# A change to a kernel

A Trainium2 kernel in Tile for eight cores. Each change is traced through the code before it is run; then its result is given, and at the end why.

## The inputs

From the reference program:

~~~python
kernel_name = 'mk_flamingo_gated_d1_seqx_r4_69a3da'
~~~

The reference program's inputs, by name, type and shape, before any split over the cores:

~~~text
x: bfloat16 [8, 256, 1024]
ctx_4096: bfloat16 [8, 256, 1024]
g_xattn: bfloat16 [1]
g_ffn: bfloat16 [1]
L0_xattn_Wt: bfloat16 [256, 256]
L0_xattn_Wp: bfloat16 [256, 256]
L0_xattn_Wg: bfloat16 [256, 256]
L0_xattn_Wz: bfloat16 [256, 32]
L0_xattn_gn_w: bfloat16 [256]
L0_xattn_gn_b: bfloat16 [256]
L0_ffn_A_w: bfloat16 [512, 1024]
L0_ffn_B_w: bfloat16 [1024, 512]
L0_ffn_Wq_w: bfloat16 [16, 1024]
L0_ffn_keys: bfloat16 [64, 16]
~~~

## The kernel

This version passes the check below. Parts that the changes do not touch are left out, as marked.

~~~python
import concourse.bass as bass
from concourse import mybir
from concourse.libnrt import PhysicalAddress, get_dma_mask_from_physical, logical_to_physical_core_id
FP32 = mybir.dt.float32
BF16 = mybir.dt.bfloat16
ACT = mybir.ActivationFunctionType
ALU = mybir.AluOpType
ET = mybir.EngineType
# ... lines 9 to 34 stand in the diff
        "x": (AX, None, None),
        "ctx_4096": (AX, None, None),
        "L0_ffn_A_w": (AX, None),
        "L0_ffn_B_w": (AX, None),
    }
def kernel(tc, ins, outs):
    nc = tc.nc
    out = outs[0]
    x_d = ins["x"][0]
    c_d = ins["ctx_4096"][0]
    v, s, g, te = nc.vector, nc.scalar, nc.gpsimd, nc.tensor
    HS = [slice(0, H), slice(H, D)]
    with tc.sbuf_pool(name="cst", bufs=1) as cp, tc.psum_pool(name="pa", bufs=7) as pa, tc.psum_pool(
        name="pw", bufs=1
    ) as pw:
        def ps(name, dt=FP32):
            return pa.tile([P, 512 if dt == FP32 else 1024], dt, name=name, tag="a")
        def sb(name, shape, dt=FP32):
            return cp.tile(shape, dt, name=name)
        def flat(t):
            return t.rearrange("p a b -> p (a b)")
        x_s = sb("x_s", [P, 2, D], BF16)
        c_s = sb("c_s", [P, 2, D], BF16)
        wt_n = sb("wt_n", [P, 2, C], BF16)
        wz_n = sb("wz_n", [P, 2, 32], BF16)
        wp_n = sb("wp_n", [P, 2, C], BF16)
        wg_n = sb("wg_n", [P, 2, C], BF16)
        a_n = sb("a_n", [80, D], BF16)
        amn = sb("amn", [80, 1])
        amb = sb("amb", [80, P], BF16)
        b_n = sb("b_n", [P, N], BF16)
# ... lines 66 to 73 stand in the diff
        wu = sb("wu", [P, H], BF16)
        ident = sb("ident", [P, P], BF16)
        identf = sb("identf", [P, P])
        grp = sb("grp", [P, P])
        dum = sb("dum", [P, 2])
# ... lines 79 to 94 stand in the diff
            g.memset(identf[:], 0.0)
            g.affine_select(out=identf[:], in_=identf[:], compare_op=ALU.not_equal, fill=1.0, base=0,
                            pattern=[[-1, P]], channel_multiplier=1)
            g.tensor_copy(out=ident[:], in_=identf[:])
            with nc.allow_non_contiguous_dma(reason="tiny"):
                g.dma_start(out=gts[:, 0:1], in_=ins["g_xattn"][:].partition_broadcast(P))
# ... lines 101 to 106 stand in the diff
            v.memset(keys_n[:, 0:64], 0.0)
            v.memset(grp[:], 0.0)
            for i in range(4):
                v.memset(grp[32 * i : 32 * i + 32, 32 * i : 32 * i + 32], 1.0 / 32.0)
            v.memset(cT[:, :, C : C + 1], 0.25)
            tiles = {}
            ops = {}
            def op(f):
                ops[f.__name__] = f
                return f
            def ev(name, dst, src):
                (s.copy if name in ON_ACT else v.tensor_copy)(out=dst, in_=src)
            def rpow(dst, src):
                g.tensor_tensor(out=dst, in0=src, in1=mhalf[:, 0 : dst.shape[1]], op=ALU.pow)
            def new(name, dt=FP32):
                tiles[name] = ps(name, dt)
                return tiles[name]
            def transp(name, n, src, rows=P, width=P):
                pt = new(name, BF16)
                for j in range(n):
                    te.transpose(pt[:, j * width : j * width + width], src(j), ident[0:width, 0:width])
                return pt
            def oct(pt):
                return pt[:].rearrange("p (a b) -> p a b", a=8)
            warm_t = pw.tile([P, H], FP32, name="warm_t", tag="w")
            def fill(n):
                for i in range(n):
                    te.matmul(warm_t[:], lhsT=wu[:, 0:P], rhs=wu[:], start=True, stop=True)
            def small(name, shape, dt=FP32):
                if name not in tiles:
                    tiles[name] = sb(name, shape, dt)
                return tiles[name]
            x1 = sb("x1", [P, 2, D], BF16)
# ... lines 140 to 155 stand in the diff
            def wzt():
                transp("wzt", 2, lambda j: wzb[:, j, :])
            @op
            def wzte():
                s.activation(out=flat(wzT[:]), in_=tiles["wzt"][:, 0:256], func=ACT.Copy, scale=32.0)
            @op
            def wc():
                pt = new("wc")
                for ct in range(2):
                    for ot in range(2):
                        te.matmul(pt[:, ct * C + ot * P : ct * C + ot * P + P],
                                  lhsT=wt_n[:, ot, ct * P : ct * P + P], rhs=wzT[:, ot, :], start=True, stop=True)
            @op
            def wce():
                ev("wce", flat(wcT_[:]), tiles["wc"][:])
            @op
            def wpp():
                transp("wpp", 4, lambda j: wp_n[:, j % 2, (j // 2) * P : (j // 2) * P + P])
            @op
            def wpTe():
                ev("wpTe", flat(wpT_[:]), tiles["wpp"][:, 0:512])
            @op
            def asum():
                if "asum" in ON_ACT:
                    s.activation(out=flat(x1[:])[0:80, 0:D], in_=a_n[:], func=ACT.Copy, scale=1.0 / D, accum_out=amn[:])
                else:
                    v.tensor_scalar(out=flat(x1[:])[0:80, 0:D], in0=a_n[:], scalar1=1.0 / D, scalar2=0.0, op0=ALU.mult,
                                    op1=ALU.add, accum_out=amn[:])
            @op
            def ac():
                v.tensor_scalar(out=amb[:], in0=wu[0:80, 0:P], scalar1=amn[:], scalar2=None, op0=ALU.subtract)
            @op
            def aS():
                pt = new("aS")
                for j in range(8):
                    te.matmul(pt[:, j * 64 : j * 64 + 64], lhsT=a_n[0:64, j * P : j * P + P], rhs=ident[0:64, 0:64],
                              start=True, stop=False)
                    te.matmul(pt[:, j * 64 : j * 64 + 64], lhsT=amb[0:64, :], rhs=ident[0:64, 0:64], start=False,
# ... lines 194 to 200 stand in the diff
                te.transpose(pt[0:80, 0:E], keys_n[:], ident[0:E, 0:E])
            @op
# ... lines 203 to 247 stand in the diff
                cc.wait_inc(cc.sems[-2], 16, acquire=[a_r[:]])
            @op
            def bS():
                transp("bS", 4, lambda j: b_n[:, j * P : j * P + P])
            @op
            def bSe():
                ev("bSe", flat(b_m[:]), tiles["bS"][:, 0:512])
            @op
            def bc3():
                cc.remote_dma_broadcast_einops(b_r[:].rearrange("p r a b -> p r (a b)"), flat(b_m[:]),
                                               remote_sem=cc.sems[-1], repeat="R p f -> S p R f")
                cc.wait_inc(cc.sems[-1], 16, acquire=[b_r[:]])
            def wcT(ct, t):
                return wcT_[:, ct, t * P : t * P + P]
            def wpT(ct, t):
                return wpT_[:, ct, t * P : t * P + P]
            wgT = sb("wgT", [P, 2, C], BF16)
            @op
            def wgp():
                transp("wgp", 4, lambda j: wg_n[:, j % 2, (j // 2) * P : (j // 2) * P + P])
            @op
            def wgTe():
                ev("wgTe", flat(wgT[:]), tiles["wgp"][:, 0:512])
            tg = sb("tg", [P, 2])
# ... lines 272 to 275 left out
            rx = sb("rx", [P, 2])
# ... lines 277 to 281 left out
            def tgop():
                s.activation(out=tg[:], in_=gts[:], func=ACT.Tanh)
            @op
            def S():
                pt = new("S")
                for t in range(2):
                    for dt in range(8):
                        te.matmul(pt[:, t : t + 1], lhsT=cT[:, dt, t * P : t * P + P], rhs=cT[:, dt, C : C + 1],
                                  start=(dt == 0), stop=(dt == 7))
            @op
            def Sse():
                v.tensor_scalar(out=cmn[:], in0=tiles["S"][:, 0:2], scalar1=4.0 / D, scalar2=None, op0=ALU.mult)
                v.tensor_copy(out=Ss[:], in_=tiles["S"][:, 0:2])
            @op
            def SSg():
                g.tensor_copy(out=SS[:, :, 0], in_=Ss[:])
                g.tensor_tensor(out=SS[:, :, 1], in0=Ss[:], in1=SS[:, :, 0], op=ALU.subtract)
            @op
# ... lines 300 to 313 stand in the diff
            @op
            def summ():
                pt = new("G")
                for k in range(2):
                    for t in range(2):
                        for ct in range(2):
                            te.matmul(pt[:, 4 * k + 2 * t : 4 * k + 2 * t + 2],
                                      lhsT=wcT(ct, t) if k else wgT[:, ct, t * P : t * P + P],
                                      rhs=SS[:, ct, :], start=(ct == 0), stop=(ct == 1))
            @op
            def suma():
                v.tensor_copy(out=flat(Gs[:]), in_=tiles["G"][:, 0:8])
            @op
            def sumb():
                v.tensor_tensor(out=G1[:], in0=Gs[:, :, 0], in1=Gs[:, :, 1], op=ALU.add)
            @op
            def sumc():
                v.tensor_scalar(out=ust[:, :, 0], in0=G1[:, 2:4], scalar1=4.0 / D, scalar2=None, op0=ALU.mult)
            at = sb("at", [P, 2])
            na = sb("na", [P, 2])
            junk = sb("junk", [P, C], BF16)
            gwh = sb("gwh", [P, 2])
            rc0 = sb("rc0", [P, 2])
            dmu = sb("dmu", [P, 2])
            sc = sb("sc", [P, 2])
            ck = sb("ck", [P, 2])
            @op
            def gates():
# ... lines 342 to 344 left out
            def gates2():
                v.tensor_scalar(out=rc0[:], in0=gnwb[:, 1, :], scalar1=tg[:, 0:1], scalar2=None, op0=ALU.mult)
                v.tensor_scalar(out=tf[:], in0=tg[:, 1:2], scalar1=2.0, scalar2=None, op0=ALU.mult)
            sq = sb("sq", [P, D], BF16)
            var = sb("var", [P, 2, 2])
            vsum = sb("vsum", [P, 2])
            r2 = sb("r2", [P, 2])
            def per_tile(t):
                tsl = slice(t * P, t * P + P)
                T = str(t)
                x1T = sb("x1T" + T, [P, 8, P], BF16)
                zg = sb("zg" + T, [P, N], BF16)
                zT = sb("zT" + T, [P, 4, P], BF16)
                y = sb("y" + T, [P, D], BF16)
                tiles["y" + T] = y
# ... lines 360 to 366 stand in the diff
                rs = sb("rs" + T, [P, 1])
                m8 = sb("m8" + T, [P, 16])
# ... lines 369 to 374 stand in the diff
                def o(name):
                    def deco(fn):
                        ops[name] = fn
                        return fn
                    return deco
                @o("xTp" + T)
                def _():
                    transp("xTp" + T, 8, lambda j: x_s[:, t, j * P : j * P + P])
                @o("cTp" + T)
                def _():
                    transp("cTp" + T, 8, lambda j: c_s[:, t, j * P : j * P + P])
                def half_ops(h):
                    k = T + str(h)
                    d4 = slice(4 * h, 4 * h + 4)
                    def quad(pt):
                        return pt[:, HS[h]].rearrange("p (a b) -> p a b", a=4)
                    @o("xT" + k + "e")
                    def _():
                        ev("xT" + k + "e", xT[:, d4, tsl], quad(tiles["xTp" + T]))
                    @o("cT" + k + "e")
                    def _():
                        ev("cT" + k + "e", cT[:, d4, tsl], quad(tiles["cTp" + T]))
                    @o("M" + k)
                    def _():
                        pt = new("M" + T) if h == 0 else tiles["M" + T]
                        for dt in range(4 * h, 4 * h + 4):
                            te.matmul(pt[:, 0 : C + 1], lhsT=xT[:, dt, tsl], rhs=cT[:, dt, :], start=(dt == 0),
                                      stop=(dt == 7))
# ... lines 403 to 405 left out
                def _():
                    for h in range(2):
                        v.bn_stats(out=xbn[:, t, 6 * h : 6 * h + 6], in_=x_s[:, t, HS[h]])
                @o("ag" + T)
                def _():
                    v.bn_aggr(out=xmv[:, t, :], in_=xbn[:, t, :])
                    v.tensor_scalar(out=xve[:, t : t + 1], in0=xmv[:, t, 1:2], scalar1=1e-5, scalar2=None,
                                    op0=ALU.add)
                @o("rx" + T)
                def _():
                    rpow(rx[:, t : t + 1], xve[:, t : t + 1])
                def h_ops(h):
                    @o("hc" + T + str(h))
                    def _():
                        hch, ch, xh = hc[:, t, HS[h]], c_s[:, t, HS[h]], x_s[:, t, HS[h]]
                        if "hc" + T + str(h) in ON_POOL:
                            g.tensor_tensor(out=hch, in0=ch, in1=tg[:, 0:1].to_broadcast([P, H]), op=ALU.mult)
                            g.tensor_tensor(out=hch, in0=hch, in1=xh, op=ALU.add)
                        else:
                            v.scalar_tensor_tensor(out=hch, in0=ch, scalar=tg[:, 0:1], in1=xh, op0=ALU.mult,
                                                   op1=ALU.add)
# ... lines 427 to 429 left out
                def _():
                    src = tiles["M" + T][:, 0 : C + 1]
                    if "mh" + T in ON_ACT:
                        s.activation(out=mh[:, t, :], in_=src, func=ACT.Identity, scale=rx[:, t : t + 1])
                    else:
                        v.tensor_scalar(out=mh[:, t, :], in0=src, scalar1=rx[:, t : t + 1], scalar2=None,
                                        op0=ALU.mult)
                def u_ops(h):
                    k = T + str(h)
                    @o("u" + k)
                    def _():
                        pt = new("u" + k)
                        for ct in range(2):
                            te.matmul(pt[:], lhsT=wcT(ct, t), rhs=c_s[:, ct, HS[h]], start=(ct == 0), stop=(ct == 1))
                    @o("usq" + k)
# ... lines 445 to 502 stand in the diff
                                           op0=ALU.mult, op1=ALU.mult, accum_out=at[:, t : t + 1])
                @o("na" + T)
                def _():
                    v.scalar_tensor_tensor(out=na[:, t : t + 1], in0=tiles["T1" + T][:, C : C + 1],
                                           scalar=G1[:, t : t + 1], in1=at[:, t : t + 1], op0=ALU.mult,
                                           op1=ALU.subtract)
                @o("gu" + T)
                def _():
                    pt = new("gp" + T)
                    te.matmul(pt[:, 0:3], lhsT=grp[:], rhs=ust[:, t, :], start=True, stop=True)
                @o("gva" + T)
                def _():
                    v.tensor_scalar(out=gjk[:], in0=tiles["gp" + T][:, 1:3], scalar1=1.0, scalar2=0.0, op0=ALU.mult,
                                    op1=ALU.add, accum_out=gus[:, 1:2])
                @o("gvb" + T)
                def _():
                    v.tensor_copy(out=gus[:, 0:1], in_=tiles["gp" + T][:, 0:1])
                @o("gvc" + T)
                def _():
                    v.scalar_tensor_tensor(out=gvr[:], in0=gus[:, 0:1], scalar=gus[:, 0:1], in1=gus[:, 1:2],
                                           op0=ALU.mult, op1=ALU.subtract)
                @o("gvd" + T)
                def _():
# ... lines 526 to 534 stand in the diff
                @o("sab" + T)
                def _():
                    v.tensor_tensor(out=aw[:], in0=ga_(), in1=gwh[:, t : t + 1], op=ALU.mult)
                @o("sac" + T)
                def _():
                    v.tensor_scalar(out=av[:], in0=av[:], scalar1=ga_(), scalar2=1e-5, op0=ALU.mult, op1=ALU.add)
                @o("rs" + T)
                def _():
                    rpow(rs[:], av[:])
                @o("sb" + T)
                def _():
                    v.tensor_tensor(out=sc[:, t : t + 1], in0=aw[:], in1=rs[:], op=ALU.mult)
                @o("rwa" + T)
                def _():
                    v.tensor_scalar(out=dmu[:, t : t + 1], in0=gus[:, 0:1], scalar1=sc[:, t : t + 1], scalar2=-1.0,
                                    op0=ALU.mult, op1=ALU.mult)
# ... lines 551 to 609 stand in the diff
                @o("vs" + T)
                def _():
                    v.scalar_tensor_tensor(out=vst, in0=var[:, t, 0:1], scalar=1e-5, in1=var[:, t, 1:2], op0=ALU.add,
                                           op1=ALU.add)
                @o("r2" + T)
                def _():
# ... lines 616 to 625 stand in the diff
                    v.max(out=m8[:, 8:16], in_=s1[:])
# ... lines 627 to 642 stand in the diff
                @o("f" + T)
                def _():
                    v.tensor_tensor(out=f[:], in0=f[:], in1=rt[:], op=ALU.mult)
                def g_ops(h):
                    k = T + str(h)
                    zsl, esl = slice(h * C, h * C + C), slice(h * 32, h * 32 + 32)
                    @o("zg" + k)
                    def _():
# ... lines 651 to 665 stand in the diff
                            pt = tiles["o" + k] if k == "00" or j else new("o" + k)
                            for nt in range(2 * j, 2 * j + 2):
                                te.matmul(pt[:], lhsT=zT[:, nt, :], rhs=b_r[:, 4 * h : 4 * h + 4, nt, :],
                                          start=(k != "00" and nt == 0), stop=(nt == 3))
                    o_part(0)
                    o_part(1)
                    if k == "00":
                        @o("res" + k)
                        def _():
                            te.matmul(new("o" + k)[:], lhsT=ident[:], rhs=x1[:, t, HS[h]], start=True, stop=False)
                    else:
                        @o("y" + k)
                        def _():
                            v.scalar_tensor_tensor(out=y[:, HS[h]], in0=tiles["o" + k][:], scalar=ck[:, t : t + 1],
                                                   in1=x1[:, t, HS[h]], op0=ALU.add, op1=ALU.add)
                    def y_part(j):
                        name = "y" + k + str(j)
                        cols = slice(h * H + j * C, h * H + j * C + C)
                        src = slice(j * C, j * C + C)
                        @o(name)
                        def _():
                            if name in ON_ACT:
                                s.activation(out=y[:, cols], in_=tiles["o" + k][:, src], func=ACT.Identity,
                                             bias=ck[:, t : t + 1])
                            else:
                                v.tensor_scalar(out=y[:, cols], in0=tiles["o" + k][:, src],
                                                scalar1=ck[:, t : t + 1], scalar2=None, op0=ALU.add)
                    if k == "00":
                        y_part(0)
                        y_part(1)
                g_ops(0)
                g_ops(1)
            per_tile(0)
# ... lines 699 to 706 stand in the diff
                    root = PhysicalAddress.from_phys(
# ... lines 708 to 728 stand in the diff
~~~

## The check

Each version is built for the chip and then run in the instruction-level simulator with its race detector on. The run must end, and the outputs must be finite and agree with the reference within bounds. A version can fail by a data race, a semaphore race, a deadlock, NaN or inf, wrong values, a read of memory that it has not written, or a refusal by the build. The simulator fills memory that was never written with NaN and refuses most reads of bytes that still belong to an earlier tile. Tile gives a tile its slot at its first write; tiles of one tag take their slots in the order in which the code first writes them, while other ready work may be reordered; a deadlock over slots is found when the kernel is built.

## Change 1, to the kernel above

~~~diff
--- before.py
+++ after.py
@@ -9,26 +9,24 @@
 P = 128
 C, D, N, E, R = 256, 1024, 512, 64, 8
 H = 512
-CHUNKS = [(0, 0, 512), (0, 512, 1024), (1, 0, 512), (1, 512, 1024)]
 AX = ("core_a", "core_b", "hbm")
 ORDER = """
-fill.5 bn0 xTp0 xTp1 xT01e bn1 xT00e cTp0 xT10e ag0 cTp1 cT00e wzbg xT11e cT10e fill.1 wpp ag1 rx0 cT01e M10
-cT11e tgop rx1 wpTe kt wzt S kte hc01 wzte wgp asum M00 Sse gates wc wgTe SSg M11 gates2 wce hc10 hc00 M01 mh1
-u01 hh0 mh0 ac summ u00 uh01 usq01 T10 uh00 hmg usq00 suma sumb RR sumc at0 gu0 RRe na0 aS gvb0 gva0 gvc0 ga0
-aSe gvd0 crx coh0 coa0 saa0 cod0 sab0 sac0 coc0 bc2 coe0 cob0 rs0 cof0 u10 cRe xRe hc11 sb0 She u11 usq10 x101
-T11 vsa0 x103 usq11 vsb0 x100 x102 Su gu1 at1 Sue xq00 vsc0 bS gvb1 na1 xq00e r20 gva1 xq03 spx0 ga1 gvc1 bSe
-mx0 gvd1 xq01 mr0 xq02 saa1 z00 xq01e my0 bc3 sac1 xq02e ms0 sab1 rs1 rt0 z01 xq03e mk0 sm0 z02 ex0 sb1 x110
-res00 rc0 bma1 z030 f0 x111 xq10 z031 zg00 xq10e xq11 zg01 xq11e zq00 z10 rwa0 bmb1 zq00e x112 var10 zq01 x113
-o000 zq01e spx1 var11 xq12 mx1 o001 mr1 rwb0 xq12e o010 vs1 y001 y000 r21 xq13 my1 o011 ms1 xq13e g0 mk1 rwa1
-z11 sm1 y01 ex1 z12 rc1 rt1 g1 z130 f1 rwb1 z131 zg10 zg11 fill.1 zq10 zq10e zq11 zq11e o100 o101 o110 y10
-o111 g2 y11 g3
+fill.5 wzbg wzt wzte bn0 xTp0 xTp1 xT01e ag0 bn1 cTp0 xT10e cTp1 tgop cT00e hc00 wc cT01e cT10e cT11e wgp wpp
+xT00e xT11e S ag1 wpTe wgTe M00 wce asum M10 rx0 Sse M01 gates hc01 rx1 M11 mh0 hmg u00 mh1 ml0 SSg u01 gates2
+usq00 hc10 ac ml1 summ T1h0 usq01 suma kt T1l0 sumb sumc kte aS at0 gu0 na0 qk aSe gvb0 ga0 gva0 qke T1h1 gvc0
+sab0 u11 bc2 gvd0 saa0 sac0 T1l1 usq11 u10 rs0 at1 hc11 bS sb0 usq10 na1 x100 ga1 bSe gu1 x101 xq00 gva1
+xq00e1 gvb1 bma0 xq01 gvc1 xq00e0 bc3 bmb0 gvd1 var01 xq01e1 xq01e0 saa1 fill.1 sp00 sp01 sac1 var00 rwa0 z000
+sab1 rs1 mx0 mr0 z010 sm0 my0 vs0 sb1 ms0 z001 r20 x110 res00 x111 ex0 xq10 z011 ge0 xq10e1 rt0 xq10e0 rc0
+xq11 bma1 f0 zg00 z100 xq11e0 xq11e1 bmb1 zg01 zq00 var11 sp10 sp11 zq00e zq01 rwb0 rwa1 mx1 o000 var10 zq01e
+sm1 mr1 o001 vs1 o010 r21 y001 y000 o011 my1 g0 ex1 ms1 rt1 z110 y01 z101 ge1 rwb1 z111 rc1 f1 zg10 zg11
+fill.1 zq10 zq10e zq11 zq11e o100 o101 o110 y10 o111 y11 g1
 """.split()
 ON_ACT = set("""
-RRe Sue aSe asum bSe cRe cT00e cT01e mh1 wce wpTe xT00e xT01e xT10e xT11e xq00e xq01e xq02e xq03e xq10e xq11e
-xq12e xq13e y000 zq00e zq11e
+aSe asum bSe cT00e cT10e kte mh0 mh1 wpTe xT01e xT10e xT11e xq00e0 xq00e1 xq10e0 xq10e1 xq11e0 xq11e1 y001
+zq11e
 """.split())
 ON_POOL = set("""
-hc10 hc11
+hc00 hc10 hc11
 """.split())
 def input_shard_spec():
     return {
@@ -66,8 +64,9 @@
         gnwb = sb("gnwb", [P, 2, 2], BF16)
         gts = sb("gts", [P, 2], BF16)
         keys_n = sb("keys_n", [E, 80], BF16)
-        a_m = sb("a_m", [P, 512], BF16)
-        a_r = sb("a_r", [P, 8, 512], BF16)
+        a_m = sb("a_m", [P, 576], BF16)
+        a_r = sb("a_r", [P, 8, 576], BF16)
+        wq_n = sb("wq_n", [80, P], BF16)
         b_m = sb("b_m", [P, 4, P], BF16)
         b_r = sb("b_r", [P, 8, 4, P], BF16)
         recv = sb("recv", [P, 8, 2, D], BF16)
@@ -79,16 +78,20 @@
         mhalf = sb("mhalf", [P, 2])
         xT = sb("xT", [P, 8, C], BF16)
         cT = sb("cT", [P, 8, C + 1], BF16)
-        with tc.collective(replica_groups=[list(range(8))], shared_outs=[a_r[:], b_r[:], recv[:]], sems=4 * len(CHUNKS) + 2) as cc, tc.manual_schedule():
+        with tc.collective(replica_groups=[list(range(8))], shared_outs=[a_r[:], b_r[:], recv[:]], sems=18) as cc, tc.manual_schedule():
             dma = nc.sync.dma_start
-            for t in range(2):
-                dma(out=x_s[:, t, :], in_=x_d[t * P : (t + 1) * P, :])
-            for t in range(2):
-                dma(out=c_s[:, t, :], in_=c_d[t * P : (t + 1) * P, :])
-            for dst, nm in ((wz_n, "Wz"), (wt_n, "Wt"), (wp_n, "Wp"), (wg_n, "Wg")):
+            def load(dst, nm):
                 dma(out=dst[:], in_=ins["L0_xattn_" + nm][:].rearrange("(t p) c -> p t c", p=P))
+            load(wz_n, "Wz")
+            load(wt_n, "Wt")
+            for dst, src in ((x_s, x_d), (c_s, c_d)):
+                for t in range(2):
+                    dma(out=dst[:, t, :], in_=src[t * P : (t + 1) * P, :])
+            load(wp_n, "Wp")
+            load(wg_n, "Wg")
             dma(out=a_n[0:64, :], in_=ins["L0_ffn_A_w"][:])
             dma(out=b_n[:], in_=ins["L0_ffn_B_w"][:])
+            pid = g.partition_id()
             v.memset(wu[:], 0.0)
             v.memset(dum[:], 0.0)
             s.activation(out=dum[:], in_=dum[:], func=ACT.Exp)
@@ -101,6 +104,7 @@
                 g.dma_start(out=gts[:, 1:2], in_=ins["g_ffn"][:].partition_broadcast(P))
                 g.dma_start(out=keys_n[:, 64:80], in_=ins["L0_ffn_keys"][:])
                 g.dma_start(out=a_n[64:80, :], in_=ins["L0_ffn_Wq_w"][:])
+                g.dma_start(out=wq_n[64:80, :], in_=ins["L0_ffn_Wq_w"][:, bass.ds(pid * P, P)])
                 g.dma_start(out=gnwb[:, 0, :], in_=ins["L0_xattn_gn_w"][:].rearrange("(t p) -> p t", p=P))
                 g.dma_start(out=gnwb[:, 1, :], in_=ins["L0_xattn_gn_b"][:].rearrange("(t p) -> p t", p=P))
             v.memset(mhalf[:], -0.5)
@@ -140,16 +144,12 @@
             wzb = sb("wzb", [P, 2, P], BF16)
             wzT = sb("wzT", [P, 2, P], BF16)
             wcT_ = sb("wcT_", [P, 2, C], BF16)
-            wpT_ = sb("wpT_", [P, 2, C])
+            wpT_ = sb("wpT_", [P, 2, C], BF16)
             keysT = sb("keysT", [80, E], BF16)
-            wR = sb("wR", [P, 8, E], BF16)
-            cRs = sb("cRs", [P, 2, E], BF16)
-            Sh = sb("Sh", [P, 2, E])
-            Sus = sb("Sus", [P, 2, E])
             @op
             def wzbg():
                 for ot in range(2):
-                    g.tensor_tensor(out=wzb[:, ot, :].rearrange("p (a b) -> p a b", a=4),
+                    v.tensor_tensor(out=wzb[:, ot, :].rearrange("p (a b) -> p a b", a=4),
                                     in0=grp[:].rearrange("p (a b) -> p a b", a=4),
                                     in1=wz_n[:, ot, :].unsqueeze(1).to_broadcast([P, 4, 32]), op=ALU.mult)
             @op
@@ -194,7 +194,7 @@
                               stop=True)
             @op
             def aSe():
-                ev("aSe", a_m[:], tiles["aS"][:, 0:512])
+                ev("aSe", a_m[:, 0:512], tiles["aS"][:, 0:512])
             @op
             def kt():
                 pt = new("kt", BF16)
@@ -203,45 +203,13 @@
             def kte():
                 ev("kte", keysT[64:80, :], tiles["kt"][64:80, 0:E])
             @op
-            def RR():
-                pt = new("RR")
-                for dt in range(8):
-                    te.matmul(pt[:, dt * E : dt * E + E], lhsT=a_n[64:80, dt * P : dt * P + P], rhs=keysT[64:80, :],
-                              start=True, stop=False)
-                    te.matmul(pt[:, dt * E : dt * E + E], lhsT=amb[64:80, :], rhs=keysT[64:80, :], start=False,
-                              stop=True)
-            @op
-            def RRe():
-                ev("RRe", flat(wR[:]), tiles["RR"][:])
-            @op
-            def crx():
-                pt = new("cx")
-                for k, src in enumerate((cT, xT)):
-                    for t in range(2):
-                        o_ = (2 * k + t) * E
-                        for dt in range(8):
-                            te.matmul(pt[:, o_ : o_ + E], lhsT=src[:, dt, t * P : t * P + P], rhs=wR[:, dt, :],
-                                      start=(dt == 0), stop=(dt == 7))
-            @op
-            def cRe():
-                ev("cRe", flat(cRs[:]), tiles["cx"][:, 0 : 2 * E])
-            @op
-            def xRe():
-                v.tensor_copy(out=flat(Sh[:]), in_=tiles["cx"][:, 2 * E : 4 * E])
-            @op
-            def She():
-                v.scalar_tensor_tensor(out=flat(Sh[:]), in0=tiles["cx"][:, 0 : 2 * E], scalar=tg[:, 0:1],
-                                       in1=flat(Sh[:]), op0=ALU.mult, op1=ALU.add)
-            @op
-            def Su():
-                pt = new("Su")
-                for t in range(2):
-                    for ct in range(2):
-                        te.matmul(pt[:, t * E : t * E + E], lhsT=wcT(ct, t), rhs=cRs[:, ct, :], start=(ct == 0),
-                                  stop=(ct == 1))
-            @op
-            def Sue():
-                ev("Sue", flat(Sus[:]), tiles["Su"][:, 0 : 2 * E])
+            def qk():
+                pt = new("qk")
+                te.matmul(pt[:, 0:E], lhsT=wq_n[64:80, :], rhs=keysT[64:80, :], start=True, stop=False)
+                te.matmul(pt[:, 0:E], lhsT=amb[64:80, :], rhs=keysT[64:80, :], start=False, stop=True)
+            @op
+            def qke():
+                ev("qke", a_m[:, 512:576], tiles["qk"][:, 0:E])
             @op
             def bc2():
                 cc.remote_dma_broadcast_einops(a_r[:], a_m[:], remote_sem=cc.sems[-2], repeat="R p f -> S p R f")
@@ -300,14 +268,11 @@
             def hmg():
                 g.tensor_scalar(out=hm[:], in0=cmn[:], scalar1=tg[:, 0:1], scalar2=None, op0=ALU.mult)
                 g.tensor_tensor(out=hm[:], in0=hm[:], in1=xmv[:, :, 0], op=ALU.add)
-            mh = sb("mh", [P, 2, C + 1])
+            mh = sb("mh", [P, 2, C + 1], BF16)
+            ml = sb("ml", [P, 2, C + 1], BF16)
             hc = sb("hc", [P, 2, D], BF16)
             ujk = sb("ujk", [P, H], BF16)
-            ujk2 = sb("ujk2", [P, H], BF16)
             ust = sb("ust", [P, 2, 3])
-            uh = sb("uh", [P, 2])
-            hh = sb("hh", [P, 1])
-            co = sb("co", [P, 4])
             nb = sb("nb", [P, 2])
             Gs = sb("Gs", [P, 4, 2])
             G1 = sb("G1", [P, 4])
@@ -360,7 +325,6 @@
                 gus = sb("gus" + T, [P, 2])
                 gvr = sb("gvr" + T, [P, 1])
                 gjk = sb("gjk" + T, [P, 2])
-                sp = sb("sp" + T, [P, E])
                 rt = sb("rt" + T, [P, 1])
                 av = sb("av" + T, [P, 1])
                 aw = sb("aw" + T, [P, 1])
@@ -369,6 +333,7 @@
                 s1 = sb("s1" + T, [P, E])
                 s2 = sb("s2" + T, [P, E])
                 ex = sb("ex" + T, [P, E])
+                sm = sb("sm" + T, [P, E])
                 ge = sb("ge" + T, [P, E])
                 ss = sb("ss" + T, [P, 1])
                 f = sb("f" + T, [P, 1])
@@ -445,58 +410,56 @@
                     def _():
                         s.activation(out=ujk[:], in_=tiles["u" + k][:], func=ACT.Square, scale=1.0 / 32.0,
                                      accum_out=ust[:, t, 1 + h : 2 + h])
-                    @o("uh" + k)
-                    def _():
-                        v.scalar_tensor_tensor(out=ujk2[:], in0=tiles["u" + k][:], scalar=2.0 / D,
-                                               in1=hc[:, t, HS[h]], op0=ALU.mult, op1=ALU.mult,
-                                               accum_out=uh[:, h : h + 1])
-                def q_ops(q):
-                    k = T + str(q)
-                    h = q // 2
-                    cols = slice(q * C, q * C + C)
-                    d2 = (2 * q, 2 * q + 1)
                     @o("x1" + k)
                     def _():
-                        v.scalar_tensor_tensor(out=x1[:, t, cols],
-                                               in0=tiles["u" + T + str(h)][:, (q % 2) * C : (q % 2) * C + C],
-                                               scalar=sc[:, t : t + 1], in1=hc[:, t, cols], op0=ALU.mult,
-                                               op1=ALU.add)
+                        v.scalar_tensor_tensor(out=x1[:, t, HS[h]], in0=tiles["u" + k][:], scalar=sc[:, t : t + 1],
+                                               in1=hc[:, t, HS[h]], op0=ALU.mult, op1=ALU.add)
                     @o("xq" + k)
                     def _():
-                        pt = new("xq" + T, BF16) if q == 0 else tiles["xq" + T]
-                        for j in d2:
-                            te.transpose(pt[:, j * P : j * P + P], x1[:, t, j * P : j * P + P], ident[:])
+                        transp("xq" + k, 4, lambda j: x1[:, t, (4 * h + j) * P : (4 * h + j) * P + P])
+                    def x1T_evac(i):
+                        q = 2 * h + i
+                        @o("xq" + k + "e" + str(i))
+                        def _():
+                            ev("xq" + k + "e" + str(i), flat(x1T[:, 2 * q : 2 * q + 2, :]),
+                               tiles["xq" + k][:, i * C : i * C + C])
+                    x1T_evac(0)
+                    x1T_evac(1)
                     @o("xq" + k + "e")
                     def _():
-                        ev("xq" + k + "e", flat(x1T[:, 2 * q : 2 * q + 2, :]), tiles["xq" + T][:, cols])
-                    def z_part(name, halves):
-                        @o(name)
+                        ev("xq" + k + "e", flat(x1T[:, 4 * h : 4 * h + 4, :]), tiles["xq" + k][:, 0:H])
+                    @o("sp" + k)
+                    def _():
+                        pt = new("sp" + T) if h == 0 else tiles["sp" + T]
+                        for dt in range(4 * h, 4 * h + 4):
+                            te.matmul(pt[:, 0:E], lhsT=x1T[:, dt, :], rhs=a_r[:, dt, 512:576], start=(dt == 0),
+                                      stop=(dt == 7))
+                    def z_part(c):
+                        @o("z" + k + str(c))
                         def _():
-                            for c in halves:
-                                zk = "z" + T + "ab"[c]
-                                pt = new(zk) if q == 0 else tiles[zk]
-                                for dt in d2:
-                                    te.matmul(pt[:, 0:C], lhsT=x1T[:, dt, :],
-                                              rhs=a_r[:, 4 * c : 4 * c + 4, dt * 64 : dt * 64 + 64],
-                                              start=(dt == 0), stop=(dt == 7))
-                    if q < 3:
-                        z_part("z" + k, (0, 1))
-                    else:
-                        z_part("z" + k + "0", (0,))
-                        z_part("z" + k + "1", (1,))
-                for q in range(4):
-                    q_ops(q)
-                @o("spx" + T)
-                def _():
-                    v.scalar_tensor_tensor(out=sp[:], in0=Sus[:, t, :], scalar=sc[:, t : t + 1], in1=Sh[:, t, :],
-                                           op0=ALU.mult, op1=ALU.add)
+                            zk = "z" + T + "ab"[c]
+                            pt = new(zk) if h == 0 else tiles[zk]
+                            for dt in range(4 * h, 4 * h + 4):
+                                te.matmul(pt[:, 0:C], lhsT=x1T[:, dt, :],
+                                          rhs=a_r[:, 4 * c : 4 * c + 4, dt * 64 : dt * 64 + 64],
+                                          start=(dt == 0), stop=(dt == 7))
+                    z_part(0)
+                    z_part(1)
                 u_ops(0)
                 u_ops(1)
-                @o("T1" + T)
-                def _():
-                    pt = new("T1" + T)
-                    for ct in range(2):
-                        te.matmul(pt[:, 0 : C + 1], lhsT=wpT(ct, t), rhs=mh[:, ct, :], start=(ct == 0), stop=(ct == 1))
+                @o("ml" + T)
+                def _():
+                    v.scalar_tensor_tensor(out=ml[:, t, :], in0=tiles["M" + T][:, 0 : C + 1],
+                                           scalar=rx[:, t : t + 1], in1=mh[:, t, :], op0=ALU.mult, op1=ALU.subtract)
+                def t1_ops(k, w):
+                    @o("T1" + k + T)
+                    def _():
+                        pt = new("T1" + T) if k == "h" else tiles["T1" + T]
+                        for ct in range(2):
+                            te.matmul(pt[:, 0 : C + 1], lhsT=wpT(ct, t), rhs=w[:, ct, :],
+                                      start=(k == "h" and ct == 0), stop=(k == "l" and ct == 1))
+                t1_ops("h", mh)
+                t1_ops("l", ml)
                 @o("at" + T)
                 def _():
                     v.scalar_tensor_tensor(out=junk[:], in0=tiles["T1" + T][:, 0:C], scalar=64.0, in1=wg_n[:, t, :],
@@ -526,9 +489,9 @@
                     v.tensor_scalar(out=gvr[:], in0=gvr[:], scalar1=0.0, scalar2=-0.25, op0=ALU.min, op1=ALU.mult)
                 @o("ga" + T)
                 def _():
-                    te.matmul(tiles["gp" + T][:, 4:5], lhsT=grp[:], rhs=na[:, t : t + 1], start=True, stop=True)
+                    te.matmul(new("ga" + T)[:, 0:1], lhsT=grp[:], rhs=na[:, t : t + 1], start=True, stop=True)
                 def ga_():
-                    return tiles["gp" + T][:, 4:5]
+                    return tiles["ga" + T][:, 0:1]
                 @o("saa" + T)
                 def _():
                     v.tensor_tensor(out=av[:], in0=ga_(), in1=gvr[:], op=ALU.mult)
@@ -551,59 +514,23 @@
                 @o("rwb" + T)
                 def _():
                     v.tensor_tensor(out=ck[:, t : t + 1], in0=dmu[:, t : t + 1], in1=rc0[:, t : t + 1], op=ALU.add)
-                @o("hh" + T)
-                def _():
-                    s.activation(out=sq[:], in_=hc[:, t, :], func=ACT.Square, scale=1.0 / 32.0, accum_out=hh[:])
                 um = ust[:, t, 0:1]
                 hmt = hm[:, t : t + 1]
-                @o("coa" + T)
-                def _():
-                    v.tensor_tensor(out=co[:, 0:1], in0=ust[:, t, 1:2], in1=ust[:, t, 2:3], op=ALU.add)
-                @o("cob" + T)
-                def _():
-                    v.tensor_tensor(out=co[:, 1:2], in0=uh[:, 0:1], in1=uh[:, 1:2], op=ALU.add)
-                @o("coh" + T)
-                def _():
-                    v.tensor_scalar(out=co[:, 2:3], in0=hh[:], scalar1=1e-5, scalar2=None, op0=ALU.add)
-                @o("coc" + T)
-                def _():
-                    v.scalar_tensor_tensor(out=co[:, 2:3], in0=hmt, scalar=hmt, in1=co[:, 2:3], op0=ALU.mult,
-                                           op1=ALU.subtract)
-                @o("cod" + T)
-                def _():
-                    v.tensor_scalar(out=co[:, 3:4], in0=um, scalar1=hmt, scalar2=2.0, op0=ALU.mult, op1=ALU.mult)
-                @o("coe" + T)
-                def _():
-                    v.scalar_tensor_tensor(out=co[:, 0:1], in0=um, scalar=um, in1=co[:, 0:1], op0=ALU.mult,
-                                           op1=ALU.subtract)
-                @o("cof" + T)
-                def _():
-                    v.tensor_tensor(out=co[:, 1:2], in0=co[:, 3:4], in1=co[:, 1:2], op=ALU.subtract)
                 @o("bma" + T)
                 def _():
-                    v.scalar_tensor_tensor(out=nb[:, 0:1], in0=um, scalar=sc[:, t : t + 1], in1=hmt, op0=ALU.mult,
+                    v.scalar_tensor_tensor(out=nb[:, t : t + 1], in0=um, scalar=sc[:, t : t + 1], in1=hmt, op0=ALU.mult,
                                            op1=ALU.add)
                 @o("bmb" + T)
                 def _():
-                    v.tensor_scalar(out=nb[:, 1:2], in0=nb[:, 0:1], scalar1=-1.0 / 32.0, scalar2=None, op0=ALU.mult)
+                    v.tensor_scalar(out=nb[:, t : t + 1], in0=nb[:, t : t + 1], scalar1=-1.0 / 32.0, scalar2=None, op0=ALU.mult)
                 def var_ops(h):
                     @o("var" + T + str(h))
                     def _():
                         s.activation(out=sq[:, HS[h]], in_=x1[:, t, HS[h]], func=ACT.Square, scale=1.0 / 32.0,
-                                     bias=nb[:, 1:2], accum_out=var[:, t, h : h + 1])
+                                     bias=nb[:, t : t + 1], accum_out=var[:, t, h : h + 1])
                 var_ops(0)
                 var_ops(1)
-                st = sc[:, t : t + 1]
                 vst = vsum[:, t : t + 1]
-                @o("vsa" + T)
-                def _():
-                    v.tensor_scalar(out=vst, in0=co[:, 0:1], scalar1=st, scalar2=co[:, 1:2], op0=ALU.mult, op1=ALU.add)
-                @o("vsb" + T)
-                def _():
-                    v.tensor_scalar(out=vst, in0=vst, scalar1=st, scalar2=co[:, 2:3], op0=ALU.mult, op1=ALU.add)
-                @o("vsc" + T)
-                def _():
-                    v.tensor_scalar(out=vst, in0=vst, scalar1=-1.0, scalar2=1e-5, op0=ALU.mult, op1=ALU.max)
                 @o("rt" + T)
                 def _():
                     v.tensor_tensor(out=rt[:], in0=r2[:, t : t + 1], in1=tf[:], op=ALU.mult)
@@ -616,10 +543,10 @@
                     rpow(r2[:, t : t + 1], vsum[:, t : t + 1])
                 @o("mx" + T)
                 def _():
-                    v.max(out=m8[:, 0:8], in_=sp[:])
+                    v.max(out=m8[:, 0:8], in_=tiles["sp" + T][:, 0:E])
                 @o("mr" + T)
                 def _():
-                    v.match_replace(out=s1[:], in_to_replace=m8[:, 0:8], in_values=sp[:],
+                    v.match_replace(out=s1[:], in_to_replace=m8[:, 0:8], in_values=tiles["sp" + T][:, 0:E],
                                     imm_value=-3e38)
                 @o("my" + T)
                 def _():
@@ -627,16 +554,17 @@
                 @o("ms" + T)
                 def _():
                     v.match_replace(out=s2[:], in_to_replace=m8[:, 8:16], in_values=s1[:], imm_value=-3e38)
-                @o("mk" + T)
-                def _():
-                    v.tensor_scalar(out=s2[:], in0=s2[:], scalar1=-2.9e38, scalar2=-1e30, op0=ALU.is_gt, op1=ALU.mult)
                 @o("sm" + T)
                 def _():
-                    v.scalar_tensor_tensor(out=ge[:], in0=sp[:], scalar=m8[:, 0:1], in1=s2[:], op0=ALU.subtract,
-                                           op1=ALU.add)
+                    v.tensor_scalar(out=sm[:], in0=tiles["sp" + T][:, 0:E], scalar1=m8[:, 0:1], scalar2=None,
+                                    op0=ALU.subtract)
                 @o("ex" + T)
                 def _():
-                    s.activation(out=ex[:], in_=ge[:], func=ACT.Exp, scale=r2[:, t : t + 1], accum_out=ss[:])
+                    s.activation(out=ex[:], in_=sm[:], func=ACT.Exp, scale=r2[:, t : t + 1])
+                @o("ge" + T)
+                def _():
+                    v.scalar_tensor_tensor(out=ge[:], in0=s2[:], scalar=-2.9e38, in1=ex[:], op0=ALU.is_le,
+                                           op1=ALU.mult, accum_out=ss[:])
                 @o("rc" + T)
                 def _():
                     v.reciprocal(out=f[:], in_=ss[:])
@@ -651,15 +579,13 @@
                         v.scalar_tensor_tensor(
                             out=zg[:, zsl].rearrange("p (e r) -> p e r", r=R),
                             in0=tiles["z" + T + "ab"[h]][:, 0:C].rearrange("p (e r) -> p e r", r=R), scalar=f[:],
-                            in1=ex[:, esl].unsqueeze(2).to_broadcast([P, 32, R]), op0=ALU.mult, op1=ALU.mult)
+                            in1=ge[:, esl].unsqueeze(2).to_broadcast([P, 32, R]), op0=ALU.mult, op1=ALU.mult)
                     @o("zq" + k)
                     def _():
-                        pt = new("zq" + T, BF16) if h == 0 else tiles["zq" + T]
-                        for j in range(2 * h, 2 * h + 2):
-                            te.transpose(pt[:, j * P : j * P + P], zg[:, j * P : j * P + P], ident[:])
+                        transp("zq" + k, 2, lambda j: zg[:, (2 * h + j) * P : (2 * h + j) * P + P])
                     @o("zq" + k + "e")
                     def _():
-                        ev("zq" + k + "e", flat(zT[:, 2 * h : 2 * h + 2, :]), tiles["zq" + T][:, zsl])
+                        ev("zq" + k + "e", flat(zT[:, 2 * h : 2 * h + 2, :]), tiles["zq" + k][:, 0:C])
                     def o_part(j):
                         @o("o" + k + str(j))
                         def _():
@@ -699,8 +625,8 @@
             per_tile(1)
             GROUPS = [(1,), (2, 4), (3, 5), (6, 7)]
             GROUP_OF = {r: i for i, grp_ in enumerate(GROUPS) for r in grp_}
-            def gather(t, c0, c1, n):
-                rows, cols = slice(t * P, t * P + P), slice(c0, c1)
+            def gather(t, n):
+                rows = slice(t * P, t * P + P)
                 y = tiles["y" + str(t)]
                 for arm in tc.SwitchCoreId([ET.Pool, ET.SP]):
                     rank = arm.logical % 8
@@ -708,21 +634,33 @@
                         logical_to_physical_core_id(arm.logical - rank, arm.node_id_4, trn_type="TRN2"))
                     if rank:
                         mask = get_dma_mask_from_physical(arm.pa.phys, root.phys)
-                        cc.remote_dma(recv[:, rank, t, cols], y[:, cols], remote_sem=cc.sems[4 * n + GROUP_OF[rank]],
-                                      pid=root.pnc, routing_id=root.rid, dma_engine_mask=mask)
+                        for h in range(2):
+                            cc.remote_dma(recv[:, rank, t, HS[h]], y[:, HS[h]],
+                                          remote_sem=cc.sems[8 * t + 4 * h + GROUP_OF[rank]], pid=root.pnc,
+                                          routing_id=root.rid, dma_engine_mask=mask)
                     else:
-                        cc.wait_entry_barrier(synchronizes=[recv[:, :, t, cols]])
-                        dma(out=out[0, rows, cols], in_=y[:, cols])
-                        for i, ranks in enumerate(GROUPS):
+                        def own(h):
+                            dma(out=out[0, rows, HS[h]], in_=y[:, HS[h]])
+                        def others(h, i):
+                            ranks = GROUPS[i]
                             rk = slice(ranks[0], ranks[-1] + 1, max(1, ranks[-1] - ranks[0]))
-                            cc.wait_inc(cc.sems[4 * n + i], sum(16 if r < 4 else 8 for r in ranks),
-                                        acquire=[recv[:, r, t, cols] for r in ranks])
-                            dma(out=out[rk, rows, cols].rearrange("b p d -> p b d"), in_=recv[:, rk, t, cols])
-            for n, (t, c0, c1) in enumerate(CHUNKS):
-                ops["g" + str(n)] = lambda t=t, c0=c0, c1=c1, n=n: gather(t, c0, c1, n)
+                            cc.wait_inc(cc.sems[8 * t + 4 * h + i], sum(16 if r < 4 else 8 for r in ranks),
+                                        acquire=[recv[:, r, t, HS[h]] for r in ranks])
+                            dma(out=out[rk, rows, HS[h]].rearrange("b p d -> p b d"), in_=recv[:, rk, t, HS[h]])
+                        cc.wait_entry_barrier(synchronizes=[recv[:, :, t, :]])
+                        own(0)
+                        others(0, 0)
+                        others(0, 1)
+                        own(1)
+                        others(0, 2)
+                        others(0, 3)
+                        for i in range(4):
+                            others(1, i)
+            ops["g0"] = lambda: gather(0, 0)
+            ops["g1"] = lambda: gather(1, 1)
             for name in ORDER:
                 if name[0:5] == "fill.":
                     fill(int(name[5:]))
                 else:
                     ops.pop(name)()
-            assert all(n[0:2] in ("hc", "hp", "hq", "uh", "hh", "co", "bm", "va", "vs") for n in ops), ops.keys()
+            assert all(n[0:2] in ("hp", "hq", "xq") for n in ops), ops.keys()
~~~

### Trace

1. Hunks in order.
 - ORDER, ON_ACT and ON_POOL are rewritten, and CHUNKS goes.
 - `a_m` and `a_r` widen from 512 to 576 columns; `wq_n` is new.
 - Collective semaphores stay at 18 (4*4+2 before).
 - Loads are reordered, and `pid` and the `wq_n` load are new.
 - `wpT_`, `mh` and `ml` are bf16.
 - `wzbg` moves to Vector.
 - RR/crx/Su give way to `qk`/`qke`.
 - Halves replace quarters in x1, xq and z; `sp` now lives in PSUM.
 - T1 is split into `h` and `l`; `ga` gets its own PSUM tile.
 - Variance comes from `var_ops` through `nb`.
 - `sm`, `ex` and `ge` replace the mask chain, and zq gets a tile per half.
 - `gather` sends a whole row tile in two halves, called as `g0` and `g1`; the final assert is narrowed.

2. Does every name in ORDER exist, and does the assert hold? `ops.pop(name)()` needs each name once. T1h0, T1l0, ml0, sp00, z000, ge0, var00, qk and qke are all defined. The leftovers are xq00e, xq01e, xq10e and xq11e, plus possibly hp/hq, and these match `("hp", "hq", "xq")`. Both bookkeeping checks pass.

3. Early data. `wzbg` reads `grp` (memset on Vector) and `wz_n` (loaded), both written earlier. M00 reads xT[:,0:4,0:128] and cT[:,0:4,0:257]; xT00e, cT00e and cT10e all precede it in ORDER. S comes after all four cT evacuations. hc00 on Pool reads `tg` after tgop. mh0 follows M01 and rx0; ml0 follows mh0 and reads one PSUM tensor (M0) with `mh` in SBUF, which is legal. T1h0 follows mh1, and T1l0 follows ml1. T1h0 opens with start and T1l0 closes with stop in one bank, while kt, between them, writes another tile.

4. Routing. `wq_n[64:80, :]` is loaded from columns pid*128 onward: core 0 takes 0:128, core 3 takes 384:512, core 7 takes 896:1024. `qk` multiplies partitions 64:80 of `wq_n` and `keysT`, then adds `amb[64:80]`; ac precedes it. `qke` writes a_m[:, 512:576] and aSe writes 0:512, both ahead of bc2, so all 576 columns are written. `sp` reads a_r[:, dt, 512:576], which needs slot dt to come from core dt. That numbering is the builder's; the Trainium skill does not say how `partition_id` numbers cores, and no contrary line is printed.

5. Does tag `a` with 7 slots deadlock? Live tiles, counted in ORDER:
 - After wc: xTp0, xTp1, cTp0, cTp1, wc = 5.
 - After wpp: xTp0, xTp1, wc, wgp, wpp = 5.
 - After gu0: u00, u01, T10, aS, gp0 = 5.
 - After u10: u00, u01, T11, u11, u10 = 5; bS makes 6, the peak.
 - After ga1: u01, u11, u10, bS, ga1 = 5; bSe frees one, gu1 takes one.
 - After z000: u11, u10, ga1, sp0, z0a = 5.
 - After xq10: z0a, z0b, o00, xq10 = 4.
 - At the end: o00, z1a, sp1, zq01 = 4.
 Six is below seven, so no first write waits on a later reader.

6. Gate chain. ga1 is called before gu1; with separate tiles it needs only na1, which precedes it. sac0 reads av after saa0, which follows gvd0; sab0 precedes sb0. bma0 follows sb0, sumc and hmg; bmb0 precedes var01 and var00; vs0 follows both. For tile 1, bmb1 precedes var11 and var10, and vs1 follows. `nb` now has a column per tile, so tile 1 does not overwrite tile 0's bias.

7. Top-16. `mx`, `mr` and `sm` read sp from PSUM with a single PSUM tensor each; m8[:, 0:1] is in SBUF. After two replacements 16 entries of s2 hold -3e38, and `is_le` against -2.9e38 gives 1 there. `ge` is ex on those and 0 elsewhere, with its sum in ss. ms0 and ex0 precede ge0; rc0, rt0 and f0 precede zg00. This agrees with the former masking.

8. Output group o00. res00 starts it with x1, o000 and o001 add nt 0..3, and zq00e and zq01e precede the matmuls that need them. y000 and y001 then write y0[:, 0:256] and y0[:, 256:512], after rwb0 has written ck. For k = "01", o010 and o011 fill tile `o01`, and only op `y01` writes y0[:, 512:1024]: `out=y[:, HS[h]]` with h = 1.

9. Does g0 follow every writer of what it reads? `ops["g0"] = lambda: gather(0, 0)` takes `y = tiles["y0"]`. A non-root rank runs `for h in range(2):` with `cc.remote_dma(recv[:, rank, t, HS[h]], y[:, HS[h]], ...)`; for h = 1 it reads y0[:, 512:1024]. Root runs own(0), then own(1), which reads the same half locally. The order in ORDER is `r21 y001 y000 o011 my1 g0 ex1 ms1 rt1 z110 y01`. So g0 is traced five ops before y01. The old order put chunk 1 (`(0, 512, 1024)`) in g1, after y01; merging the halves into g0 moved that read ahead.

10. Could dependency tracking still put y01 first? Dependencies come from access history in traced order. When g0 is traced, y0[:, 512:1024] has no earlier writer: y000 and y001 cover 0:512, and `y` is allocated per tile in a pool with bufs=1, with no memset printed. The later y01 therefore becomes a write after a read, held behind the DMA. Reordering of ready work cannot reverse that edge. The bytes read were never written on any schedule.

11. Does g1 share this? It ends ORDER, after y10 and y11, so both halves of y1 exist. Semaphores run 8*t+4*h+group = 0..15, with 16 and 17 for the broadcasts, so no index is shared. Wait totals: group 0 expects 16, group (2,4) expects 24, (3,5) expects 24, (6,7) expects 16, from the unchanged formula. The waits see one increment stream each.

12. Weighing. Slots, names, semaphores and arithmetic close. What remains is g0 reading the second half of y0 before y01 writes it, on every core and every schedule. Never-written bytes hold NaN in the simulator, so NaN in the output would be the downstream sign; the read itself comes first. The forecast is a refused or flagged read of unwritten SBUF at g0, with NaN as the nearest alternative.

Verdict before the run: it reads memory that it has not written, or goes out of bounds (chance of passing: 4 in 100).

### Result

The version read memory that it had not written, or went out of bounds.

~~~text
concourse.bass_interp.WorkerFailure: Worker process crashed during simulation: 3 (exit code 1), 4 (exit code 1), 6 (exit code 1), 7 (exit code 1)
Worker 3 raised RuntimeError: Attempt to read data for sbuf tensor y0_211 (id: 73) accessed memory that's uninitialized
(The other workers' errors are in this exception's `raised`, and on stderr.)
~~~

## Trying a fix

Steps 9 and 10 hold. Worker 3's uninitialized `y0_211` is `tiles["y0"]`: ORDER calls `g0` before `y01`, sole writer of columns 512:1024, which the h = 1 send reads. A repair can call `g0` after `y01`; `g1` already follows `y10` and `y11`.

~~~diff
--- before.py
+++ after.py
@@ -19,5 +19,5 @@
 sab1 rs1 mx0 mr0 z010 sm0 my0 vs0 sb1 ms0 z001 r20 x110 res00 x111 ex0 xq10 z011 ge0 xq10e1 rt0 xq10e0 rc0
 xq11 bma1 f0 zg00 z100 xq11e0 xq11e1 bmb1 zg01 zq00 var11 sp10 sp11 zq00e zq01 rwb0 rwa1 mx1 o000 var10 zq01e
-sm1 mr1 o001 vs1 o010 r21 y001 y000 o011 my1 g0 ex1 ms1 rt1 z110 y01 z101 ge1 rwb1 z111 rc1 f1 zg10 zg11
+sm1 mr1 o001 vs1 o010 r21 y001 y000 o011 my1 ex1 ms1 rt1 z110 y01 g0 z101 ge1 rwb1 z111 rc1 f1 zg10 zg11
 fill.1 zq10 zq10e zq11 zq11e o100 o101 o110 y10 o111 y11 g1
 """.split()
~~~

With `y000`, `y001` and `y01` traced first, both sends of `g0` and the root's own(1) depend on written bytes. The move allocates no tile and changes no count: the order of PSUM first writes stays, and semaphores 0 to 15 keep their totals. The remaining risk is a fault hidden behind the early stop, such as a value error from the `wq_n` routing or a race in the gather. The printed code shows neither, so passing is likely. Chance of passing: 88 in 100.

The patched version passed the check.

The run confirms the cure: the moved `g0` has a traced writer for both halves of y0, and the check passes, though not on a chip. The h = 0 sends and the root's own(0), now called after `y01`, give up their earlier place in ORDER. A gather split per half could keep it.

## Why change 1 failed

Dependencies follow the order in which the code issues the accesses, so a writer called later can only wait on the read. Before the change `CHUNKS` gave each half its own op, and chunk 1 went out in `g1`, called after `y01`. A chip would be harmed too (not run): the code sends old SBUF contents as columns 512:1024 of tile 0's output rows, a quarter of each core's output.

The trace in hindsight. Steps 9 and 10 decided it, by the true cause.

Step 5, "At the end: o00, z1a, sp1, zq01 = 4": that is the count at `zq01`; the last tiles, o10 and o11, are live together only from `o110` to `y10`, 2. Its peak of six stands.

Step 11, "The waits see one increment stream each": groups (2, 4), (3, 5) and (6, 7) each have two senders on one semaphore; only (1,) has one. The totals 16, 24, 24 and 16 are right.

Step 4 rested on unseen core numbering, and step 10's "no memset printed" on left-out lines. The first result settles the latter: no earlier write covered those bytes. The pass of the patched version, which keeps the `wq_n` load and its use, settles the numbering for the simulator.

To carry over. When two sends that covered separate column ranges are merged into one op, check that this op's place in the order follows the writer of every range it now reads, not just the first.
